# Input loads moved to the sync queue, per-block transposed input, and a re-timed layer-norm closing schedule

A Trainium2 kernel in raw Bass, reviewed for correctness before it was run.

## The reference

~~~python
import numpy as np
import jax
import jax.numpy as jnp
def _softmax(x, axis=-1):
    return jax.nn.softmax(x, axis=axis)
def _gelu(x):
    return jax.nn.gelu(x, approximate=True)
def _silu(x):
    return jax.nn.silu(x)
def _sigmoid(x):
    return jax.nn.sigmoid(x)
def _layernorm(x, axis=-1, eps=1e-05):
    m = jnp.mean(x, axis=axis, keepdims=True)
    v = jnp.var(x, axis=axis, keepdims=True)
    return (x - m) / jnp.sqrt(v + eps)
def _scatter_add(tgt, idx, src, axis=0):
    return tgt.at[idx].add(src)
def _segment_sum(src, seg, n):
    return jax.ops.segment_sum(src, seg, n)
kernel_name = 'mk_adj_resnorm_d2_adj_r2_ae2b60'
def setup_inputs(seed: int=0):
    np.random.seed(seed)
    _w = jnp.asarray
    def _rec_inputs():
        import jax
        import jax.numpy as jnp
        _gk = jax.random.key(seed)
        x = -0.000929 + 1 * jax.random.normal(jax.random.fold_in(_gk, 1), (4096, 128), jnp.float32)
        _a = jax.random.bernoulli(jax.random.fold_in(_gk, 2), 0.00390625, (4096, 4096))
        _a = jnp.logical_or(_a, jnp.eye(4096, dtype=bool))
        _af = _a.astype(jnp.float32)
        _af = _af * jax.random.uniform(jax.random.fold_in(_gk, 3), (4096, 4096), jnp.float32, 0.05, 1)
        adj = _af
        return (x, adj)
    x, adj = _rec_inputs()
    def _L0_gnn_setup():
        import jax, jax.numpy as jnp
        import numpy as np
        N = 4096
        H = 128
        key = jax.random.key(seed)
        k_x, k_A, k_W = jax.random.split(key, 3)
        x = jax.random.normal(k_x, (N, H), dtype=jnp.float32)
        A = jax.random.uniform(k_A, (N, N), dtype=jnp.float32)
        alpha = jnp.array([0.5], dtype=jnp.float32)
        bound = 1.0 / np.sqrt(H)
        W = jax.random.uniform(k_W, (H, H), dtype=jnp.float32, minval=-bound, maxval=bound)
        b = jnp.zeros((H,), dtype=jnp.float32)
        t = jnp.zeros((1,), dtype=jnp.float32)
        return {'t': t, 'x': x, 'A': A, 'alpha': alpha, 'W': W, 'b': b}
    _L0_gnn_all = _L0_gnn_setup()
    _L0_gnn_in = {k: v for k, v in _L0_gnn_all.items() if k in ('t', 'alpha', 'W', 'b')}
    del _L0_gnn_all
    def _L1_gnn_setup():
        import jax, jax.numpy as jnp
        import numpy as np
        K = 5
        TAU = 0.5
        N = 4096
        IN_DIM = 128
        OUT_DIM = 128
        def _cheb_coeff(k_order: int, tau: float) -> jnp.ndarray:
            ks = jnp.arange(k_order, dtype=jnp.float32)
            x_k = jnp.cos(jnp.pi * (ks + 0.5) / k_order)
            return 2.0 / k_order * jnp.exp(-tau * x_k)
        key = jax.random.key(seed)
        k1, k2, k3 = jax.random.split(key, 3)
        x = jax.random.normal(k1, (N, IN_DIM), dtype=jnp.float32)
        laplacian = jax.random.normal(k2, (N, N), dtype=jnp.float32) / np.sqrt(N)
        limit = np.sqrt(6.0 / (IN_DIM + OUT_DIM))
        theta = jax.random.uniform(k3, (K, IN_DIM, OUT_DIM), dtype=jnp.float32, minval=-limit, maxval=limit)
        return {'x': x, 'laplacian': laplacian, 'theta': theta}
    _L1_gnn_all = _L1_gnn_setup()
    _L1_gnn_in = {k: v for k, v in _L1_gnn_all.items() if k in ('theta',)}
    del _L1_gnn_all
    return {'x': x, 'adj': adj, 'L0_gnn_t': _L0_gnn_in['t'], 'L0_gnn_alpha': _L0_gnn_in['alpha'], 'L0_gnn_W': _L0_gnn_in['W'], 'L0_gnn_b': _L0_gnn_in['b'], 'L1_gnn_theta': _L1_gnn_in['theta']}
def reference(x, adj, L0_gnn_t, L0_gnn_alpha, L0_gnn_W, L0_gnn_b, L1_gnn_theta):
    import jax
    import jax.numpy as jnp
    def _L0_gnn_ref(t, x, A, alpha, W, b):
        import jax, jax.numpy as jnp
        import numpy as np
        N = 4096
        H = 128
        a = alpha[0]
        A_prime = a * A
        diag = jnp.diagonal(A_prime) + (1.0 - a)
        A_prime = A_prime.at[jnp.arange(N), jnp.arange(N)].set(diag)
        out_degree = A_prime.sum(axis=1)
        inv_deg = jnp.where(out_degree == 0.0, 0.0, 1.0 / out_degree)
        x = inv_deg[:, None] * A_prime @ x
        x = x @ W.T + b
        return jax.nn.relu(x)
    def _L1_gnn_ref(x, laplacian, theta):
        import jax, jax.numpy as jnp
        import numpy as np
        K = 5
        TAU = 0.5
        N = 4096
        IN_DIM = 128
        OUT_DIM = 128
        def _cheb_coeff(k_order: int, tau: float) -> jnp.ndarray:
            ks = jnp.arange(k_order, dtype=jnp.float32)
            x_k = jnp.cos(jnp.pi * (ks + 0.5) / k_order)
            return 2.0 / k_order * jnp.exp(-tau * x_k)
        coeff = _cheb_coeff(K, TAU)
        tx_prev, tx_curr = (x, laplacian @ x)
        tx_list = [tx_prev, tx_curr]
        for _ in range(2, K):
            tx_next = 2.0 * (laplacian @ tx_curr) - tx_prev
            tx_list.append(tx_next)
            tx_prev, tx_curr = (tx_curr, tx_next)
        tx_stack = jnp.stack(tx_list, axis=0)
        return jnp.einsum('kni,kio,k->no', tx_stack, theta, coeff)
    x = _layernorm(x + _L0_gnn_ref(L0_gnn_t, x, adj, L0_gnn_alpha, L0_gnn_W, L0_gnn_b), axis=-1)
    x = _layernorm(x + _L1_gnn_ref(x, adj, L1_gnn_theta), axis=-1)
    return x
_drawn_inputs = setup_inputs
def setup_inputs(seed=0):
    import zlib
    import numpy as np
    out = dict(_drawn_inputs(seed))
    spreads = {'L0_gnn_b': (0.0, 0.1)}
    factors = {}
    for name, (base, spread) in spreads.items():
        noise = np.random.default_rng([zlib.crc32(name.encode()), seed]).standard_normal(out[name].shape)
        drawn = base * np.exp(spread * noise) if base else spread * noise
        out[name] = jnp.asarray(drawn.astype(out[name].dtype))
    for name, factor in factors.items():
        out[name] = (out[name] * factor).astype(out[name].dtype)
    return out
~~~

## The kernel before

This version passed the check below.

~~~python
from contextlib import ExitStack
import numpy as np
import concourse.bass as bass
from concourse import mybir
ALU = mybir.AluOpType
ACT = mybir.ActivationFunctionType
F32 = mybir.dt.float32
F32R = mybir.dt.float32r
P = 128
N = 4096
BLK = 512
NB = N // BLK
MT = BLK // P
K = 5
SWEEPS = K
PT = 2
PPB = MT // PT
PW = PT * BLK
RAW_SLOTS = 5
SPLIT_SLOTS = 7
LAG = 3
AHEAD = SPLIT_SLOTS - 1 - LAG
EPS = 1e-5
TAU = 0.5
COEFF = [float(2.0 / K * np.exp(-TAU * np.cos(np.pi * (k + 0.5) / K))) for k in range(K)]
def plan_pieces():
    blocks, steps = [], []
    for s in range(SWEEPS):
        rows = range(NB) if s % 2 == 0 else range(NB - 1, -1, -1)
        for n in rows:
            g = len(steps)
            before = list(range(n)) if s % 2 == 0 else list(range(NB - 1, n, -1))
            twice = s < SWEEPS - 1 and bool(before)
            steps.append(dict(s=s, g=g, n=n, twice=twice))
            if s == 0:
                once, due = list(range(n, NB)), list(before)
                for q in range(NB):
                    if (q + 1) * n // NB > n - len(due):
                        blocks.append((g, n, due.pop(0), True))
                    else:
                        blocks.append((g, n, once.pop(0), False))
            else:
                blocks.append((g, n, n, False))
                if g % NB == 1:
                    blocks[-2], blocks[-1] = blocks[-1], blocks[-2]
                blocks += [(g, n, m, twice) for m in before]
    pieces = [dict(s=steps[g]["s"], g=g, n=n, m=m, part=q, twice=twice)
              for g, n, m, twice in blocks for q in range(PPB)]
    for h, pc in enumerate(pieces):
        st = steps[pc["g"]]
        pc["cur_starts"] = "first" not in st
        st.setdefault("first", h)
        st["last"] = h
        if pc["twice"]:
            pc["next_starts"] = "next_first" not in st
            st.setdefault("next_first", h)
            st["next_last"] = h
    return pieces, steps
def plan_order(pieces, steps):
    made_by = {(st["s"] + 1, st["n"]): st["g"] for st in steps}
    order, closing, lagging = [], [], []
    pos = 0
    def close(key):
        while closing and ("turn", key) in [it for _, it in closing]:
            order.append(closing.pop(0)[1])
    def emit(kind, h):
        nonlocal pos
        pc = pieces[h]
        j = pc["s"] + (kind == "next")
        if j >= 1:
            g = made_by[(j, pc["m"])]
            if kind == "cur" and ("turn", g) in [it for _, it in closing]:
                while lagging:
                    emit("next", lagging.pop(0))
            close(g)
        while closing and closing[0][0] <= pos:
            order.append(closing.pop(0)[1])
        order.append((kind, h))
        pos += 1
        if kind == "cur" and h == steps[pc["g"]]["last"]:
            g = pc["g"]
            stages = CLOSING[0 if pc["s"] == 0 else 2 if pc["s"] == SWEEPS - 1 else 1]
            closing.extend((pos + d, (stage, g)) for d, stage in stages)
    for h, pc in enumerate(pieces):
        emit("cur", h)
        if pc["twice"]:
            lagging.append(h)
        while lagging and lagging[0] <= h - LAG:
            emit("next", lagging.pop(0))
    order += [it for _, it in closing]
    return order
CLOSING = [
    [(2, "w"), (3, "deg"), (7, "dev"), (8, "norm"), (10, "turn"), (12, "theta")],
    [(2, "turn"), (4, "theta")],
    [(2, "out"), (3, "dev"), (4, "norm")],
]
def graph_layers(nc, a_pieces, x_nat, x_t, alpha, w_t, b, theta, out):
    pieces, steps = plan_pieces()
    order = plan_order(pieces, steps)
    made_by = {(st["s"] + 1, st["n"]): st["g"] for st in steps}
    part = {st["g"]: q for q, st in enumerate(x for x in steps if x["twice"])}
    sweep0 = [h for h, pc in enumerate(pieces) if pc["s"] == 0]
    released = {}
    for kind, h in order:
        if kind == "next" or kind == "cur" and not pieces[h]["twice"]:
            released[h] = len(released) + 1
    FINAL = (SWEEPS - 1) * NB
    with ExitStack() as ctx:
        def sb(name, shape, dt=F32):
            return ctx.enter_context(nc.sbuf_tensor(name, shape, dt))
        def ps(name, shape):
            return ctx.enter_context(nc.psum_tensor(name, shape, F32))
        def sem(name):
            return ctx.enter_context(nc.semaphore(name))
        raw = sb("raw", [P, RAW_SLOTS, PW])
        a_hi = sb("a_hi", [P, SPLIT_SLOTS, PW], F32R)
        a_lo = sb("a_lo", [P, SPLIT_SLOTS, PW], F32R)
        v_hi = sb("v_hi", [P, 2, N], F32R)
        v_lo = sb("v_lo", [P, 2, N], F32R)
        vt = sb("vt", [P, 2, N])
        yt = sb("yt", [P, N])
        th = sb("th", [P, K, P])
        wt = sb("wt", [P, P])
        bb = sb("bb", [P, P])
        al = sb("al", [P, 2])
        ident = sb("ident", [P, P])
        ones = sb("ones", [P, 1])
        eps = sb("eps", [P, 1])
        sum_pool = sb("sum_pool", [P, 2, BLK])
        sum_dve = sb("sum_dve", [P, 2, BLK])
        zt = sb("zt", [P, BLK])
        nat = sb("nat", [P, 2, BLK])
        deg = sb("deg", [P, 5, MT])
        stats = sb("stats", [P, MT, 6])
        mv = sb("mv", [P, MT, 2])
        std = sb("std", [P, MT])
        rstd = sb("rstd", [P, MT])
        shift = sb("shift", [P, MT])
        p_cur = [ps(f"p_cur{q}", [P, BLK]) for q in range(2)]
        p_next = [ps(f"p_next{q}", [P, BLK]) for q in range(2)]
        p_turn = ps("p_turn", [P, BLK])
        p_theta = ps("p_theta", [P, BLK])
        p_rows = ps("p_rows", [P, BLK])
        p_deg = ps("p_deg", [P, MT])
        raw_in = [sem(f"raw_in{q}") for q in range(RAW_SLOTS)]
        x_in = [sem(f"x_in{c}") for c in range(NB)]
        xt_in, al_in, w_in, b_in, th_in = sem("xt_in"), sem("al_in"), sem("w_in"), sem("b_in"), sem("th_in")
        alpha_ready, consts_ready, zeroed, eps_ready = sem("alpha_ready"), sem("consts_ready"), sem("zeroed"), sem("eps_ready")
        theta_ready = sem("theta_ready")
        x_hi_ready, x_lo_ready, x_scaled = sem("x_hi_ready"), sem("x_lo_ready"), sem("x_scaled")
        hi_ready, lo_ready = sem("hi_ready"), sem("lo_ready")
        pool_summed, pool_chain = sem("pool_summed"), sem("pool_chain")
        dve_chain = sem("dve_chain")
        piece_used = sem("piece_used")
        cur_done = sem("cur_done")
        joined = sem("joined")
        part_kept = sem("part_kept")
        w_done, deg_done, pre_ready, var_ready, std_ready, rstd_ready, nat_ready = (
            sem("w_done"), sem("deg_done"), sem("pre_ready"), sem("var_ready"), sem("std_ready"), sem("rstd_ready"), sem("nat_ready"))
        turned, vt_copied = sem("turned"), sem("vt_copied")
        v_hi_ready, v_lo_ready = sem("v_hi_ready"), sem("v_lo_ready")
        theta_done, y_added = sem("theta_done"), sem("y_added")
        out_done, stored = sem("out_done"), [sem(f"stored{q}") for q in range(2)]
        def col(n):
            return slice(n * BLK, (n + 1) * BLK)
        def tile(n, t):
            return slice(n * BLK + t * P, n * BLK + (t + 1) * P)
        def t4(t):
            return slice(t * P, (t + 1) * P)
        def pool_tiles(h):
            return PT if pieces[h]["part"] == 0 else PT - 1
        def raw_tile(h, t):
            return raw[:, h % RAW_SLOTS, t * BLK:(t + 1) * BLK]
        def ln_index(g):
            return g if g < NB else NB + g - FINAL
        block = ctx.enter_context(nc.Block())
        @block.sync
        def _(sp):
            for i, pc in enumerate(pieces):
                if i >= RAW_SLOTS:
                    sp.wait_ge(hi_ready, i - RAW_SLOTS + 1)
                    sp.wait_ge(lo_ready, i - RAW_SLOTS + 1)
                    sp.wait_ge(pool_summed, min(i - RAW_SLOTS + 1, len(sweep0)))
                sp.dma_start(raw[:, i % RAW_SLOTS, :], a_pieces[pc["n"], pc["m"], pc["part"]]).then_inc(raw_in[i % RAW_SLOTS], 16)
        @block.gpsimd
        def _(pool):
            chain = [0]
            def link(ins):
                chain[0] += 1
                ins.then_inc(pool_chain, 1)
                pool.wait_ge(pool_chain, chain[0])
            link(nc.gpsimd.memset(ident[:], 0.0))
            link(nc.gpsimd.affine_select(out=ident[:], in_=ident[:], compare_op=ALU.not_equal, fill=1.0, base=0,
                                         pattern=[[-1, P]], channel_multiplier=1))
            nc.gpsimd.memset(ones[:], 1.0).then_inc(consts_ready, 1)
            for h in sweep0:
                k = pieces[h]["g"]
                acc = sum_pool[:, k % 2, :]
                pool.wait_ge(raw_in[h % RAW_SLOTS], 16 * (h // RAW_SLOTS + 1))
                tiles = [raw_tile(h, t) for t in range(pool_tiles(h))]
                if pieces[h]["cur_starts"]:
                    if k >= 2:
                        pool.wait_ge(deg_done, k - 1)
                    nc.gpsimd.tensor_tensor(acc, tiles[0], tiles[1], ALU.add).then_inc(pool_summed, 1)
                else:
                    for a in tiles[:-1]:
                        link(nc.gpsimd.tensor_tensor(acc, acc, a, ALU.add))
                    nc.gpsimd.tensor_tensor(acc, acc, tiles[-1], ALU.add).then_inc(pool_summed, 1)
                pool.wait_ge(pool_summed, h + 1)
            for st in steps[FINAL:]:
                n, q = st["n"], ln_index(st["g"])
                pool.wait_ge(nat_ready, MT * (q + 1))
                pool.dma_start(out[n], nat[:, q % 2, :].rearrange("p (t f) -> p t f", t=MT)).then_inc(stored[q % 2], 16)
            for done in stored:
                pool.wait_ge(done, 16 * NB // 2)
        @block.scalar
        def _(act):
            for c in range(NB):
                act.dma_start(yt[:, col(c)], x_nat[c]).then_inc(x_in[c], 16)
                if c == 0:
                    act.dma_start(al[:, 0:1], alpha.to_broadcast([P, 1])).then_inc(al_in, 16)
            act.dma_start(vt[:, 0, :], x_t).then_inc(xt_in, 16)
            act.dma_start(wt[:], w_t).then_inc(w_in, 16)
            act.dma_start(bb[:], b.to_broadcast([P, P])).then_inc(b_in, 16)
            act.dma_start(th[:], theta).then_inc(th_in, 16)
            def split_hi(i):
                pc = pieces[i]
                if pc["g"] == 0 and pc["part"] == 0:
                    m = pc["m"]
                    act.wait_ge(x_in[m], 16)
                    nc.scalar.activation(v_hi[:, 0, col(m)], yt[:, col(m)], ACT.Copy).then_inc(x_hi_ready, 1)
                act.wait_ge(raw_in[i % RAW_SLOTS], 16 * (i // RAW_SLOTS + 1))
                if i >= SPLIT_SLOTS:
                    act.wait_ge(piece_used, released[i - SPLIT_SLOTS])
                nc.scalar.activation(a_hi[:, i % SPLIT_SLOTS, :], raw[:, i % RAW_SLOTS, :], ACT.Copy).then_inc(hi_ready, 1)
            def deviation(q):
                act.wait_ge(var_ready, q + 1)
                if q == 0:
                    act.wait_ge(eps_ready, 1)
                else:
                    act.wait_ge(rstd_ready, q)
                nc.scalar.activation(std[:], mv[:, :, 1], ACT.Sqrt, bias=eps[:]).then_inc(std_ready, 1)
            def normalise(q, src):
                act.wait_ge(rstd_ready, q + 1)
                for t in range(MT):
                    nc.scalar.activation(nat[:, q % 2, t4(t)], src[:, t4(t)], ACT.Identity, bias=shift[:, t:t + 1],
                                         scale=rstd[:, t:t + 1]).then_inc(nat_ready, 1)
            for h in range(AHEAD):
                split_hi(h)
            for kind, i in order:
                if kind == "cur":
                    if i + AHEAD < len(pieces):
                        split_hi(i + AHEAD)
                    pc = pieces[i]
                    if pc["s"] == 0 and i == steps[pc["g"]]["last"] - 4:
                        if pc["g"] == 0:
                            act.wait_ge(xt_in, 16)
                            act.wait_ge(alpha_ready, 1)
                        nc.scalar.activation(vt[:, 0, col(pc["n"])], vt[:, 0, col(pc["n"])], ACT.Copy,
                                             scale=al[:, 1:2]).then_inc(x_scaled, 1)
                    continue
                if kind == "next":
                    continue
                g = i
                s, n = steps[g]["s"], steps[g]["n"]
                q = ln_index(g)
                if kind == "dev":
                    deviation(q)
                elif kind == "norm" and s == 0:
                    normalise(q, nat[:, q % 2, :])
                    act.wait_ge(nat_ready, MT * (q + 1))
                    nc.scalar.activation(v_hi[:, 1, col(n)], nat[:, q % 2, :], ACT.Copy).then_inc(v_hi_ready, 1)
                elif kind == "norm":
                    if g >= FINAL + 2:
                        act.wait_ge(stored[q % 2], 16 * ((g - FINAL) // 2))
                    else:
                        act.wait_ge(v_lo_ready, NB)
                    normalise(q, p_rows)
                elif kind == "turn" and s == 0:
                    act.wait_ge(turned, g + 1)
                    nc.scalar.copy(vt[:, 1, col(n)], p_turn[:]).then_inc(vt_copied, 1)
                elif kind == "turn":
                    act.wait_ge(turned, g + 1)
                    nc.scalar.activation(v_hi[:, (s + 1) % 2, col(n)], p_turn[:], ACT.Copy).then_inc(v_hi_ready, 1)
        @block.vector
        def _(dve):
            chain = [0]
            def link(ins):
                chain[0] += 1
                ins.then_inc(dve_chain, 1)
                dve.wait_ge(dve_chain, chain[0])
            nc.vector.memset(eps[:], EPS).then_inc(eps_ready, 1)
            def split_lo(i):
                pc = pieces[i]
                if pc["g"] == 0 and pc["part"] == 0:
                    m = pc["m"]
                    dve.wait_ge(x_hi_ready, m + 1)
                    nc.vector.tensor_tensor(v_lo[:, 0, col(m)], yt[:, col(m)], v_hi[:, 0, col(m)].bitcast(F32),
                                            ALU.subtract).then_inc(x_lo_ready, 1)
                dve.wait_ge(raw_in[i % RAW_SLOTS], 16 * (i // RAW_SLOTS + 1))
                if pc["s"] == 0:
                    k = pc["g"]
                    acc = sum_dve[:, k % 2, :]
                    for t in range(pool_tiles(i), PT):
                        if i == steps[k]["first"] + PPB - 1:
                            if k >= 2:
                                dve.wait_ge(deg_done, k - 1)
                            link(nc.vector.tensor_copy(acc, raw_tile(i, t)))
                        else:
                            link(nc.vector.tensor_tensor(acc, acc, raw_tile(i, t), ALU.add))
                dve.wait_ge(hi_ready, i + 1)
                if i >= SPLIT_SLOTS:
                    dve.wait_ge(piece_used, released[i - SPLIT_SLOTS])
                nc.vector.tensor_tensor(a_lo[:, i % SPLIT_SLOTS, :], raw[:, i % RAW_SLOTS, :],
                                        a_hi[:, i % SPLIT_SLOTS, :].bitcast(F32), ALU.subtract).then_inc(lo_ready, 1)
            def join(g):
                s, n = steps[g]["s"], steps[g]["n"]
                if g in part:
                    dve.wait_ge(cur_done, part[g] + 1)
                else:
                    dve.wait_ge(piece_used, released[steps[g]["last"]])
                src = p_cur[g % 2][:]
                dst = vt[:, (s + 1) % 2, col(n)]
                before = made_by.get((s, n))
                if s >= 1 and before in part:
                    dve.wait_ge(part_kept, part[before] + 1)
                if s == 0:
                    dve.wait_ge(x_scaled, g + 1)
                    if g >= 1:
                        dve.wait_ge(w_done, g)
                    ins = nc.vector.scalar_tensor_tensor(out=zt[:], in0=src, scalar=al[:, 0:1], in1=vt[:, 0, col(n)],
                                                         op0=ALU.mult, op1=ALU.add)
                elif s == 1 and before in part:
                    ins = nc.vector.tensor_tensor(dst, src, dst, ALU.add)
                elif s == 1:
                    ins = nc.vector.tensor_copy(dst, src)
                else:
                    ins = nc.vector.scalar_tensor_tensor(out=dst, in0=src, scalar=2.0, in1=dst, op0=ALU.mult,
                                                         op1=ALU.add if before in part else ALU.subtract)
                ins.then_inc(joined, 1)
            def keep_part(g):
                s, n = steps[g]["s"], steps[g]["n"]
                dve.wait_ge(piece_used, released[steps[g]["next_last"]])
                src, dst = p_next[part[g] % 2][:], vt[:, s % 2, col(n)]
                if s == 0:
                    dve.wait_ge(joined, g + 1)
                    ins = nc.vector.tensor_copy(dst, src)
                else:
                    ins = nc.vector.scalar_tensor_tensor(out=dst, in0=src, scalar=2.0, in1=dst, op0=ALU.mult,
                                                         op1=ALU.subtract)
                ins.then_inc(part_kept, 1)
            def variance(q, src):
                for t in range(MT):
                    ins = nc.vector.bn_stats(stats[:, t, :], src[:, t4(t)])
                link(ins)
                for t in range(MT):
                    ins = nc.vector.bn_aggr(mv[:, t, :], stats[:, t, :])
                ins.then_inc(var_ready, 1)
            def layer0_rows(g):
                n = steps[g]["n"]
                rows = nat[:, g % 2, :]
                dve.wait_ge(w_done, g + 1)
                dve.wait_ge(deg_done, g + 1)
                if g == 0:
                    dve.wait_ge(b_in, 16)
                if g >= 1:
                    dve.wait_ge(nat_ready, MT * g)
                if g >= 2:
                    dve.wait_ge(turned, g - 1)
                link(nc.vector.tensor_scalar(deg[:, 0, :], p_deg[:], al[:, 0:1], al[:, 1:2], ALU.mult, ALU.add))
                link(nc.vector.tensor_scalar(deg[:, 1, :], deg[:, 0, :], 0.0, None, ALU.is_equal))
                link(nc.vector.tensor_tensor(deg[:, 2, :], deg[:, 0, :], deg[:, 1, :], ALU.add))
                link(nc.vector.reciprocal(deg[:, 3, :], deg[:, 2, :]))
                link(nc.vector.tensor_tensor(deg[:, 2, :], deg[:, 3, :], deg[:, 1, :], ALU.mult))
                link(nc.vector.tensor_tensor(deg[:, 4, :], deg[:, 3, :], deg[:, 2, :], ALU.subtract))
                for t in range(MT):
                    ins = nc.vector.scalar_tensor_tensor(out=rows[:, t4(t)], in0=p_rows[:, t4(t)],
                                                         scalar=deg[:, 4, t:t + 1], in1=bb[:], op0=ALU.mult, op1=ALU.add)
                link(ins)
                nc.vector.scalar_tensor_tensor(out=rows, in0=rows, scalar=0.0, in1=yt[:, col(n)], op0=ALU.max,
                                               op1=ALU.add).then_inc(pre_ready, 1)
                dve.wait_ge(pre_ready, g + 1)
                variance(g, rows)
            def inverse_deviation(q):
                dve.wait_ge(std_ready, q + 1)
                if q >= 1:
                    dve.wait_ge(nat_ready, MT * q)
                link(nc.vector.reciprocal(rstd[:], std[:]))
                nc.vector.scalar_tensor_tensor(out=shift[:], in0=mv[:, :, 0], scalar=-1.0, in1=rstd[:], op0=ALU.mult,
                                               op1=ALU.mult).then_inc(rstd_ready, 1)
            def split_v_lo(g):
                s, n = steps[g]["s"], steps[g]["n"]
                dve.wait_ge(v_hi_ready, g + 1)
                src = nat[:, g % 2, :] if s == 0 else p_turn[:]
                nc.vector.tensor_tensor(v_lo[:, (s + 1) % 2, col(n)], src,
                                        v_hi[:, (s + 1) % 2, col(n)].bitcast(F32), ALU.subtract).then_inc(v_lo_ready, 1)
            def add_term(g):
                s, n = steps[g]["s"], steps[g]["n"]
                dve.wait_ge(theta_done, g + 1)
                if s >= 1:
                    dve.wait_ge(y_added, made_by[(s, n)] + 1)
                other = vt[:, 1, col(n)] if s == 0 else yt[:, col(n)]
                nc.vector.tensor_tensor(yt[:, col(n)], p_theta[:], other, ALU.add).then_inc(y_added, 1)
            for h in range(AHEAD):
                split_lo(h)
            for kind, i in order:
                if kind == "cur":
                    if i + AHEAD < len(pieces):
                        split_lo(i + AHEAD)
                    if i == 0:
                        dve.wait_ge(al_in, 16)
                        nc.vector.tensor_scalar(al[:, 1:2], al[:, 0:1], -1.0, 1.0, ALU.mult,
                                                ALU.add).then_inc(alpha_ready, 1)
                        dve.wait_ge(alpha_ready, 1)
                    if i == 4:
                        dve.wait_ge(th_in, 16)
                        for k in range(K):
                            ins = nc.vector.tensor_scalar(th[:, k, :], th[:, k, :], COEFF[k], None, ALU.mult)
                        ins.then_inc(theta_ready, 1)
                    g = pieces[i]["g"]
                    if i == steps[g]["last"]:
                        join(g)
                    continue
                if kind == "next":
                    g = pieces[i]["g"]
                    if i == steps[g]["next_last"]:
                        keep_part(g)
                    continue
                g = i
                if kind == "deg":
                    layer0_rows(g)
                elif kind == "out":
                    dve.wait_ge(out_done, g - FINAL + 1)
                    dve.wait_ge(nat_ready, MT * ln_index(g))
                    variance(ln_index(g), p_rows)
                elif kind == "norm":
                    inverse_deviation(ln_index(g))
                elif kind == "turn":
                    split_v_lo(g)
                elif kind == "theta":
                    add_term(g)
        @block.tensor
        def _(pe):
            def use_piece(h, ahead):
                pc = pieces[h]
                g, m = pc["g"], pc["m"]
                st = steps[g]
                j = pc["s"] + ahead
                if ahead:
                    bank = p_next[part[g] % 2]
                    starts, ends = pc["next_starts"], h == st["next_last"]
                    if starts and part[g] >= 2:
                        pe.wait_ge(part_kept, part[g] - 1)
                else:
                    bank = p_cur[g % 2]
                    starts, ends = pc["cur_starts"], h == st["last"]
                    if starts and g >= 2:
                        pe.wait_ge(joined, g - 1)
                    pe.wait_ge(hi_ready, h + 1)
                    pe.wait_ge(lo_ready, h + 1)
                if j == 0:
                    if g == 0:
                        pe.wait_ge(x_hi_ready, m + 1)
                        pe.wait_ge(x_lo_ready, m + 1)
                else:
                    pe.wait_ge(v_hi_ready, made_by[(j, m)] + 1)
                    pe.wait_ge(v_lo_ready, made_by[(j, m)] + 1)
                for t in range(PT):
                    hi = a_hi[:, h % SPLIT_SLOTS, t * BLK:(t + 1) * BLK]
                    lo = a_lo[:, h % SPLIT_SLOTS, t * BLK:(t + 1) * BLK]
                    at = tile(m, pc["part"] * PT + t)
                    vh, vl = v_hi[:, j % 2, at], v_lo[:, j % 2, at]
                    nc.tensor.matmul(bank[:], vh, hi, start=starts and t == 0, stop=False)
                    nc.tensor.matmul(bank[:], vh, lo, start=False, stop=False)
                    ins = nc.tensor.matmul(bank[:], vl, hi, start=False, stop=ends and t == PT - 1)
                if ahead or not pc["twice"]:
                    ins.then_inc(piece_used, 1)
                elif ends:
                    ins.then_inc(cur_done, 1)
            def project(g):
                if g == 0:
                    pe.wait_ge(w_in, 16)
                pe.wait_ge(joined, g + 1)
                if g >= 1:
                    pe.wait_ge(pre_ready, g)
                for t in range(MT):
                    ins = nc.tensor.matmul(p_rows[:, t4(t)], zt[:, t4(t)], wt[:], start=True, stop=True)
                ins.then_inc(w_done, 1)
            def degrees(g):
                if g == 0:
                    pe.wait_ge(consts_ready, 1)
                else:
                    pe.wait_ge(pre_ready, g)
                pe.wait_ge(pool_summed, steps[g]["last"] + 1)
                pe.wait_ge(lo_ready, steps[g]["last"] + 1)
                for t in range(MT):
                    nc.tensor.matmul(p_deg[:, t:t + 1], sum_pool[:, g % 2, t4(t)], ones[:], start=True, stop=False)
                    ins = nc.tensor.matmul(p_deg[:, t:t + 1], sum_dve[:, g % 2, t4(t)], ones[:], start=False, stop=True)
                ins.then_inc(deg_done, 1)
            def turn(g):
                s, n = steps[g]["s"], steps[g]["n"]
                if s == 0:
                    pe.wait_ge(nat_ready, MT * (g + 1))
                    if g >= 1:
                        pe.wait_ge(vt_copied, g)
                else:
                    pe.wait_ge(joined, g + 1)
                    if g == NB:
                        pe.wait_ge(vt_copied, NB)
                    else:
                        pe.wait_ge(v_lo_ready, g)
                for t in range(MT):
                    src = nat[:, g % 2, t4(t)] if s == 0 else vt[:, (s + 1) % 2, tile(n, t)]
                    ins = nc.tensor.transpose(p_turn[:, t4(t)], src, ident[:])
                ins.then_inc(turned, 1)
            def term(g):
                s, n = steps[g]["s"], steps[g]["n"]
                if g == 0:
                    pe.wait_ge(theta_ready, 1)
                if s == 0:
                    pe.wait_ge(vt_copied, g + 1)
                if g >= 1:
                    pe.wait_ge(y_added, g)
                nc.tensor.matmul(p_theta[:], th[:, s, :], vt[:, (s + 1) % 2, col(n)], start=True,
                                 stop=True).then_inc(theta_done, 1)
            def output_rows(g):
                s, n = steps[g]["s"], steps[g]["n"]
                pe.wait_ge(joined, g + 1)
                pe.wait_ge(y_added, FINAL)
                if g == FINAL:
                    pe.wait_ge(pre_ready, NB)
                pe.wait_ge(nat_ready, MT * ln_index(g))
                for t in range(MT):
                    nc.tensor.matmul(p_rows[:, t4(t)], yt[:, tile(n, t)], ident[:], start=True, stop=False)
                    ins = nc.tensor.matmul(p_rows[:, t4(t)], vt[:, (s + 1) % 2, tile(n, t)], th[:, K - 1, :],
                                           start=False, stop=True)
                ins.then_inc(out_done, 1)
            for kind, i in order:
                if kind == "cur":
                    use_piece(i, 0)
                elif kind == "next":
                    use_piece(i, 1)
                elif kind == "w":
                    project(i)
                elif kind == "deg":
                    degrees(i)
                elif kind == "turn":
                    turn(i)
                elif kind == "theta":
                    term(i)
                elif kind == "out":
                    output_rows(i)
def kernel(x, adj, L0_gnn_t, L0_gnn_alpha, L0_gnn_W, L0_gnn_b, L1_gnn_theta):
    import concourse.bacc as bacc
    from concourse.bass_utils import run_bass_kernel_spmd
    x, adj, w, theta = (np.asarray(v) for v in (x, adj, L0_gnn_W, L1_gnn_theta))
    arrays = {
        "a_pieces": np.ascontiguousarray(adj.reshape(NB, BLK, NB, PPB, PT, P).transpose(0, 2, 3, 5, 4, 1)).reshape(NB, NB, PPB, P, PW),
        "x_nat": np.ascontiguousarray(x.reshape(NB, MT, P, P).transpose(0, 2, 1, 3)).reshape(NB, P, BLK),
        "x_t": np.ascontiguousarray(x.T),
        "alpha": np.asarray(L0_gnn_alpha).reshape(1, 1),
        "w_t": np.ascontiguousarray(w.T),
        "b": np.asarray(L0_gnn_b).reshape(1, P),
        "theta": np.ascontiguousarray(theta.transpose(1, 0, 2)),
    }
    nc = bacc.Bacc("TRN2", target_bir_lowering=False, num_devices=1)
    args = [nc.dram_tensor(name, a.shape, mybir.dt.from_np(a.dtype), kind="ExternalInput").ap()
            for name, a in arrays.items()]
    out = nc.dram_tensor("out", (NB, MT, P, P), F32, kind="ExternalOutput").ap()
    graph_layers(nc, *args, out.rearrange("n t p f -> n p t f"))
    r = run_bass_kernel_spmd(nc, [arrays], core_ids=[0])
    return r.results[0]["out"].reshape(N, P)
~~~

## The change

The change frees the scalar engine's queue at the start by issuing every input load from the sync engine, interleaved with the adjacency pieces so that each operand arrives shortly before its first use. The transposed input is laid out per block and loaded one 512-column block per row step, with one semaphore per block. The closing schedule gains a separate `rstd` stage, so that the vector engine's reciprocal and the scalar engine's normalisation sit at different positions and neither engine stalls on the other.

~~~diff
--- before.py
+++ after.py
@@ -89,11 +89,11 @@
             emit("next", lagging.pop(0))
     order += [it for _, it in closing]
     return order
 CLOSING = [
-    [(2, "w"), (3, "deg"), (7, "dev"), (8, "norm"), (10, "turn"), (12, "theta")],
+    [(2, "w"), (3, "deg"), (6, "dev"), (8, "rstd"), (9, "norm"), (10, "turn"), (12, "theta")],
     [(2, "turn"), (4, "theta")],
-    [(2, "out"), (3, "dev"), (4, "norm")],
+    [(2, "out"), (3, "dev"), (4, "rstd"), (5, "norm")],
 ]
 def graph_layers(nc, a_pieces, x_nat, x_t, alpha, w_t, b, theta, out):
     pieces, steps = plan_pieces()
     order = plan_order(pieces, steps)
@@ -143,9 +143,10 @@
         p_rows = ps("p_rows", [P, BLK])
         p_deg = ps("p_deg", [P, MT])
         raw_in = [sem(f"raw_in{q}") for q in range(RAW_SLOTS)]
         x_in = [sem(f"x_in{c}") for c in range(NB)]
-        xt_in, al_in, w_in, b_in, th_in = sem("xt_in"), sem("al_in"), sem("w_in"), sem("b_in"), sem("th_in")
+        xt_in = [sem(f"xt_in{c}") for c in range(NB)]
+        al_in, w_in, b_in, th_in = sem("al_in"), sem("w_in"), sem("b_in"), sem("th_in")
         alpha_ready, consts_ready, zeroed, eps_ready = sem("alpha_ready"), sem("consts_ready"), sem("zeroed"), sem("eps_ready")
         theta_ready = sem("theta_ready")
         x_hi_ready, x_lo_ready, x_scaled = sem("x_hi_ready"), sem("x_lo_ready"), sem("x_scaled")
         hi_ready, lo_ready = sem("hi_ready"), sem("lo_ready")
@@ -181,8 +182,18 @@
                     sp.wait_ge(hi_ready, i - RAW_SLOTS + 1)
                     sp.wait_ge(lo_ready, i - RAW_SLOTS + 1)
                     sp.wait_ge(pool_summed, min(i - RAW_SLOTS + 1, len(sweep0)))
                 sp.dma_start(raw[:, i % RAW_SLOTS, :], a_pieces[pc["n"], pc["m"], pc["part"]]).then_inc(raw_in[i % RAW_SLOTS], 16)
+                if pc["g"] == 0 and pc["part"] == 0:
+                    sp.dma_start(yt[:, col(pc["m"])], x_nat[pc["m"]]).then_inc(x_in[pc["m"]], 16)
+                if i == 4:
+                    sp.dma_start(al[:, 0:1], alpha.to_broadcast([P, 1])).then_inc(al_in, 16)
+                if i == 8:
+                    sp.dma_start(wt[:], w_t).then_inc(w_in, 16)
+                    sp.dma_start(bb[:], b.to_broadcast([P, P])).then_inc(b_in, 16)
+                    sp.dma_start(th[:], theta).then_inc(th_in, 16)
+                if pc["s"] == 0 and i == steps[pc["g"]]["first"] + 9:
+                    sp.dma_start(vt[:, 0, col(pc["n"])], x_t[pc["n"]]).then_inc(xt_in[pc["n"]], 16)
         @block.gpsimd
         def _(pool):
             chain = [0]
             def link(ins):
@@ -214,16 +225,8 @@
             for done in stored:
                 pool.wait_ge(done, 16 * NB // 2)
         @block.scalar
         def _(act):
-            for c in range(NB):
-                act.dma_start(yt[:, col(c)], x_nat[c]).then_inc(x_in[c], 16)
-                if c == 0:
-                    act.dma_start(al[:, 0:1], alpha.to_broadcast([P, 1])).then_inc(al_in, 16)
-            act.dma_start(vt[:, 0, :], x_t).then_inc(xt_in, 16)
-            act.dma_start(wt[:], w_t).then_inc(w_in, 16)
-            act.dma_start(bb[:], b.to_broadcast([P, P])).then_inc(b_in, 16)
-            act.dma_start(th[:], theta).then_inc(th_in, 16)
             def split_hi(i):
                 pc = pieces[i]
                 if pc["g"] == 0 and pc["part"] == 0:
                     m = pc["m"]
@@ -252,10 +255,10 @@
                     if i + AHEAD < len(pieces):
                         split_hi(i + AHEAD)
                     pc = pieces[i]
                     if pc["s"] == 0 and i == steps[pc["g"]]["last"] - 4:
+                        act.wait_ge(xt_in[pc["n"]], 16)
                         if pc["g"] == 0:
-                            act.wait_ge(xt_in, 16)
                             act.wait_ge(alpha_ready, 1)
                         nc.scalar.activation(vt[:, 0, col(pc["n"])], vt[:, 0, col(pc["n"])], ACT.Copy,
                                              scale=al[:, 1:2]).then_inc(x_scaled, 1)
                     continue
@@ -411,9 +414,9 @@
                         dve.wait_ge(al_in, 16)
                         nc.vector.tensor_scalar(al[:, 1:2], al[:, 0:1], -1.0, 1.0, ALU.mult,
                                                 ALU.add).then_inc(alpha_ready, 1)
                         dve.wait_ge(alpha_ready, 1)
-                    if i == 4:
+                    if i == 12:
                         dve.wait_ge(th_in, 16)
                         for k in range(K):
                             ins = nc.vector.tensor_scalar(th[:, k, :], th[:, k, :], COEFF[k], None, ALU.mult)
                         ins.then_inc(theta_ready, 1)
@@ -432,9 +435,9 @@
                 elif kind == "out":
                     dve.wait_ge(out_done, g - FINAL + 1)
                     dve.wait_ge(nat_ready, MT * ln_index(g))
                     variance(ln_index(g), p_rows)
-                elif kind == "norm":
+                elif kind == "rstd":
                     inverse_deviation(ln_index(g))
                 elif kind == "turn":
                     split_v_lo(g)
                 elif kind == "theta":
@@ -556,9 +559,9 @@
     x, adj, w, theta = (np.asarray(v) for v in (x, adj, L0_gnn_W, L1_gnn_theta))
     arrays = {
         "a_pieces": np.ascontiguousarray(adj.reshape(NB, BLK, NB, PPB, PT, P).transpose(0, 2, 3, 5, 4, 1)).reshape(NB, NB, PPB, P, PW),
         "x_nat": np.ascontiguousarray(x.reshape(NB, MT, P, P).transpose(0, 2, 1, 3)).reshape(NB, P, BLK),
-        "x_t": np.ascontiguousarray(x.T),
+        "x_t": np.ascontiguousarray(x.reshape(NB, BLK, P).transpose(0, 2, 1)),
         "alpha": np.asarray(L0_gnn_alpha).reshape(1, 1),
         "w_t": np.ascontiguousarray(w.T),
         "b": np.asarray(L0_gnn_b).reshape(1, P),
         "theta": np.ascontiguousarray(theta.transpose(1, 0, 2)),
~~~

## The check

The check is the build for the chip, then a run in the instruction-level simulator with its race detector on. The run must end, and the outputs must be finite and agree with the reference within bounds. The ways it can end:

A. it passes
B. a data race: two accesses to the same memory (SBUF, PSUM or DRAM) that nothing orders, a PSUM bank conflict among them
C. a semaphore race: a wait that different increments can meet, or an increment or clear that is not ordered with a wait and can change what the wait sees
D. deadlock or hang: instructions wait on each other for ever, whether the build finds the cycle, the simulator stops, or the run times out
E. NaN or inf turns up in an output or on the way
F. wrong values: finite, but they differ from the reference by more than the check allows
G. a read of memory that was never written or still holds another tile's data, or an access out of bounds
H. the build refuses the kernel: no space, an operand or instruction that the hardware rules do not allow, or a check of the builder such as low-precision accumulation
I. the chip stops the program with an error

## The review, before the run

**Order of loads against waits (deadlock).** The sync loop first blocks at `i >= RAW_SLOTS`, that is at i = 5.
- `al` is issued at i = 4, before any wait. The vector engine needs it at cur 0, after `split_lo(3)`, so no cycle forms.
- `x_nat` block m follows piece 2m. `split_hi(2m)` waits for `x_in[m]`, and sync reaches i = 2m on `hi_ready`, `lo_ready` and `pool_summed` of at most 2m-4. All three come from earlier pieces.
- `wt`, `bb` and `th` go out at i = 8, which needs counts of 4. `th_in` is waited on at cur 12. `w_in` and `b_in` are waited on after step 0's last piece, 15.
- The `x_t` block goes out at `first + 9` = 16g+9, which needs counts of 16g+5. Scalar waits for `xt_in[n]` at `last - 4` = 16g+11. The vector engine produces `lo_ready` 16g+5 at cur 16g+2. It first needs `x_scaled` in `join(g)`, at cur 16g+15.

**`vt[:, 0, col(n)]`, now loaded late.** This is the place that deserves the least trust.
- The other sweep-0 accesses to those columns are the in-place scale, `join(g)` and `keep_part(g)`.
- The scale follows `act.wait_ge(xt_in[pc["n"]], 16)`, which is now outside the `g == 0` test and runs for every block.
- `join` waits for `x_scaled`, and `keep_part` waits for `joined`.
- Sweep 0's turn copy, theta term and `add_term` use slot 1. Slot 0 is rewritten by `keep_part` behind those waits and next in sweep 1, so a late load cannot overwrite live data.

**`yt`.** Scalar waits for `x_in[m]`. The vector engine is ordered through `x_hi_ready`. Later writes by `add_term` follow those waits.

**`th`.** Scaling moves to cur 12 and still precedes theta of step 0, which lies 12 positions after piece 15. The tensor engine waits for `theta_ready`.

**New `rstd` stage.**
- The order is deg, dev, rstd, norm, turn. `var_ready`, `std_ready`, `rstd_ready` and `nat_ready` connect these stages in that direction.
- Only the vector engine handles `rstd`, and it no longer acts on `norm`. There is exactly one `inverse_deviation` per q, giving 16 increments of `rstd_ready`.
- `std` is protected by the wait `rstd_ready >= q`. `rstd` and `shift` are protected by `nat_ready >= MT*q`.
- `mv` is safe because the next `variance` follows a wait on `nat_ready`, which is downstream of both readers.

**FIFO of closings.**
- At the sweep 0 to 1 boundary, `close(7)` pops dev, rstd, norm and turn in list order before piece (8,7,7) is used.
- In the last sweep, step 33 ends two pieces after step 32. Its `out` is due at p+4, but it queues behind norm 32 at p+5. So `out` 33 comes after norm 32, which is what `pe.wait_ge(nat_ready, MT * ln_index(g))` needs.
- Theta 31 still precedes `out` 32, so the wait `y_added >= FINAL` can be met.

**PSUM `p_rows`.** `out_done`, `var_ready`, `rstd_ready` and `nat_ready` order matmul, statistics, normalise and the next matmul. The four-bank choice for `p_cur` and `p_next` is unchanged.

**Semaphores.** Each `xt_in` and `x_in` semaphore receives one DMA and one increment of 16, so a wait has a single meaning. The total is about 60, well under the 256 that the Trainium skill's overview gives.

**Layout.** `x.reshape(NB, BLK, P).transpose(0, 2, 1)` gives `x_t[n]` as [128, 512] with element (f, c) = x[512n+c, f]. Those are the same bytes the old `x.T` placed in `vt[:, 0, col(n)]`.

**Build.** The moved transfers are plain same-dtype copies. The Trainium skill's DMA page treats sync and scalar issue alike as hardware descriptor generation, so the move brings no new restriction. SBUF and PSUM allocations are unchanged.

**Numerics.** No arithmetic changes.

Chances: A 93%, B 2%, C 1%, D 2%, E 0.3%, F 0.7%, G 0.5%, H 0.4%, I 0.1%.

Forecast: A.

## The result

The version passed the check.

## Why

The version passed, and the code gives each changed place its own order. No run isolates a part, so the variants below are reasoned and not run.

**The late load of `vt[:, 0, col(n)]`.** Sync issues block n behind piece 16g+9. At i = 16g+9 the waits `i - RAW_SLOTS + 1` ask for 16g+5. Scalar waits with `act.wait_ge(xt_in[pc["n"]], 16)` at cur 16g+11, after `split_hi(16g+14)`. That split needs piece 16g+14, which sync issues after the `x_t` block, so the load is always issued by then.
- By that wait `hi_ready` can reach 16g+15, ten more than sync needed.
- `join` follows through `x_scaled`, and `keep_part` follows through `joined`.
- Had the new wait stayed under `if pc["g"] == 0:`, blocks 1 to 7 would have been scaled in place with no wait on their own `xt_in`, behind waits on `raw_in` of pieces that sync issues later; whether that variant fails is open (not run).
- Had block n been issued only behind piece 16g+20, four pieces into the next step (the printed test could not express that, since a step has 16 pieces), sync would need `hi_ready` 16g+16. In code order scalar's `xt_in` wait precedes the split that gives 16g+16, so scalar would wait for sync and sync for scalar (not run).

**Loads of `x_nat`, `al`, `w`, `b` and `theta`.** Block m of `x_nat` follows piece 2m, and `split_hi(2m)` needs nothing that sync issues later than that. `al` goes out at i = 4, before sync's first blocking wait at i = 5. The other three go out at i = 8, which needs counts of 4. Scalar and vector reach 4 at cur 0 at the latest, and Pool reaches it after pieces 0 to 3. The wait at `i == 12` therefore cannot hold up sync's issue at i = 8.

**The `rstd` stage.** Scalar, vector and tensor walk the same `order`, so a wait among them on a producer that stands earlier in that list makes no cycle by itself.
- `dev` (6), `rstd` (8) and `norm` (9) stand in the direction of `std_ready`, then `rstd_ready`, then `nat_ready`.
- Tensor and scalar have no branch for `rstd`, and vector no longer has one for `norm`, so `inverse_deviation` runs once per index.
- `dve.wait_ge(nat_ready, MT * q)` still guards `rstd` and `shift`. `act.wait_ge(rstd_ready, q)` still guards `std`.
- If `rstd` had been listed after `norm` with a cur piece between, scalar's `norm` would stand first and wait for `rstd_ready`. Vector, short of its own `rstd`, would wait in `split_lo` for a `hi_ready` that scalar gives only after `norm`. That is a deadlock (not run).

**The first-in, first-out list of closings.** At the sweep 0 to 1 boundary the last piece of step 7 is 127. Counting `emit` calls from there, w and deg come out at their due positions. `close(7)` then pops dev, rstd, norm and turn before piece 130, which reads the new vector. In the last sweep step 33 ends two pieces after step 32, and `out` 33 queues behind `norm` 32. This meets `pe.wait_ge(nat_ready, MT * ln_index(g))`.

**Layout.** `x.reshape(NB, BLK, P).transpose(0, 2, 1)` holds x[512n+c, f] at [n, f, c]. Those are the same values in the same places as the one large transposed load.

**Not settled.** No timing is shown, so whether the new positions shorten the kernel is open. The pass does not say how close the error is to the bound.

## On a chip

The pass leaves numerical accuracy on silicon open: the Trainium skill's page "ScalarE: Activation LUTs" gives `Sqrt` a loose error budget and advises checking it empirically, and `std` goes through it. How the `ACT.Copy` rounding into `F32R` compares with the simulator is supported by nothing shown. The kernel's speed on a chip is likewise not shown.

## The review in hindsight

The forecast of A was right. The deciding step was the trace of `vt[:, 0, col(n)]`, with the finding that the `xt_in` wait "is now outside the `g == 0` test and runs for every block". The check that dev, rstd and norm stand in the direction of their semaphores closed the other large risk. The account of `close(7)` and of step 33 holds when the `emit` calls are counted.

There is one small slip in the numbers. The review says vector produces `lo_ready` 16g+5 "at cur 16g+2". With `AHEAD` = 3, `split_lo(16g+4)` runs at cur 16g+1, so the count arrives one piece sooner. The slip only makes the margin look smaller.

The review also gave a produced count for the vector engine alone, although it placed scalar's wait at 16g+11. The tighter cycle would run through scalar, which blocks on `xt_in` and also produces the `hi_ready` that sync needs. That margin, 16g+15 available against 16g+5 needed, was left unwritten.

## What to carry to other kernels

When loads move onto a queue that also waits for buffer slots to be freed, compute for each load the counts that the queue needs before issuing it, and what the consumer has already produced when it blocks on that load. When one whole load is split into per-block loads, check that the wait runs for every block and is not left under a first-trip test. When a stage is split in a schedule that several engines walk in the same order, check that each wait's producer stands earlier in that order, or at the same entry with the waits there running in one direction, and that each engine's share of the work runs under exactly one stage name.
